# A change to a kernel

A Trainium2 kernel in raw Bass. Each change is traced through the code before it is run; then its result is given, and at the end why.

## The inputs

From the reference program:

~~~python
kernel_name = 'mk_decoder_postln_d2_seqx_r8_7b1a79'
~~~

The reference program's inputs, by name, type and shape:

~~~text
x: float32 [32, 128, 128]
ctx_1024: float32 [32, 77, 128]
fside_Bx16xSxS2_0: float32 [32, 16, 128, 77]
fside_SxS2_0: float32 [128, 77]
mask_BxS2_bf0: bool [32, 77]
L0_attn_wq: float32 [128, 128]
L0_attn_wk: float32 [128, 128]
L0_attn_wv: float32 [128, 128]
L0_attn_wo: float32 [128, 128]
L0_xattn_Wq1: float32 [8, 128, 16]
L0_xattn_Wk1: float32 [8, 128, 16]
L0_xattn_Wv1: float32 [8, 128, 16]
L0_xattn_Wo1: float32 [128, 128]
L0_xattn_Wq2: float32 [8, 128, 16]
L0_xattn_Wk2: float32 [8, 128, 16]
L0_xattn_Wv2: float32 [8, 128, 16]
L0_xattn_Wo2: float32 [128, 128]
L0_xattn_E1: float32 [64, 128]
L0_xattn_D1: float32 [128, 64]
L0_xattn_E2: float32 [64, 128]
L0_xattn_D2: float32 [128, 64]
L0_xattn_g1: float32 [128]
L0_xattn_b1: float32 [128]
L0_xattn_g2: float32 [128]
L0_xattn_b2: float32 [128]
L0_xattn_g3: float32 [128]
L0_xattn_b3: float32 [128]
L0_ffn_router_w: float32 [8, 128]
L0_ffn_router_bias: float32 [8]
L0_ffn_sw1: float32 [128, 256]
L0_ffn_sw3: float32 [128, 256]
L0_ffn_sw2: float32 [256, 128]
L0_ffn_ew1: float32 [8, 128, 128]
L0_ffn_ew2: float32 [8, 128, 128]
L1_attn_ln_w: float32 [128]
L1_attn_ln_b: float32 [128]
L1_attn_W_in: float32 [128, 512]
L1_attn_conv_w: float32 [256, 1, 4]
L1_attn_conv_b: float32 [256]
L1_attn_W_xproj: float32 [256, 40]
L1_attn_W_dt: float32 [8, 256]
L1_attn_b_dt: float32 [256]
L1_attn_A_log: float32 [256, 16]
L1_attn_D_param: float32 [256]
L1_attn_W_out: float32 [256, 128]
L1_xattn_Wq: float32 [128, 128]
L1_xattn_bq: float32 [128]
L1_xattn_Wk: float32 [128, 128]
L1_xattn_bk: float32 [128]
L1_xattn_Wv: float32 [128, 128]
L1_xattn_bv: float32 [128]
L1_xattn_Wo: float32 [128, 128]
L1_xattn_bo: float32 [128]
L1_ffn_gate_W: float32 [8, 128]
L1_ffn_W_gate: float32 [8, 512, 128]
L1_ffn_W_up: float32 [8, 512, 128]
L1_ffn_W_down: float32 [8, 128, 512]
~~~

## The kernel

This version passes the check below. Parts that the changes do not touch are left out, as marked.

~~~python
from contextlib import ExitStack
import concourse.bass as bass
import numpy as np
from concourse import mybir
F32 = mybir.dt.float32
BF16 = mybir.dt.bfloat16
ALU = mybir.AluOpType
ACT = mybir.ActivationFunctionType
AX_X = mybir.AxisListType.X
P = 128
B = 32
D = 128
GB = 4
NG = B // GB
T = GB * P
S2 = 77
EPS = 1e-5
BIG = 1e30
UPTO = 6
class Core:
    def __init__(self, nc, ctx, dram):
        self.nc, self.ctx, self.dram, self.phase = nc, ctx, dram, []
    def sb(self, name, shape, dt=F32, ctx=None):
        return (ctx or self.ctx).enter_context(self.nc.sbuf_tensor(name, shape, dt))
    def sem(self, name):
        return self.ctx.enter_context(self.nc.semaphore(name))
    def sems(self, prefix, names):
        made = {n: self.nc.alloc_semaphore(name=prefix + n) for n in names.split()}
        self.phase += made.values()
        return made
    def end_phase(self, ctx):
        ctx.close()
        self.nc.clear_and_free_semaphores(self.phase)
        self.nc.all_engine_barrier()
        self.phase = []
def group(c, g):
    return c.X[:, bass.ds(g * GB, GB), :]
def flat(ap):
    return ap.rearrange("p b d -> p (b d)")
def ln_stats(dve, nc, src, ln, s, n):
    for b in range(GB):
        ins = nc.vector.bn_stats(ln["st"][:, b, :], src[:, b, :])
    dve.drain()
    for b in range(GB):
        ins = nc.vector.bn_aggr(ln["mv"][:, b, :], ln["st"][:, b, :])
    ins.then_inc(s["mv"], 1)
def ln_rstd(pool, nc, ln, s, n):
    pool.wait_ge(s["mv"], n)
    nc.gpsimd.tensor_tensor(ln["lv"][:, :], ln["mv"][:, :, 1], ln["eps"][:, :], ALU.add).then_inc(s["lv"], 1)
    pool.wait_ge(s["lv"], n)
    nc.gpsimd.tensor_tensor(ln["rs"][:, :], ln["lv"][:, :], ln["half"][:, :], ALU.pow).then_inc(s["rs"], 1)
def ln_apply(dve, nc, out, src, ln, s, n, done):
    dve.wait_ge(s["rs"], n)
    for b in range(GB):
        ins = nc.vector.tensor_scalar(out[:, b, :], src[:, b, :], ln["mv"][:, b, 0:1], ln["rs"][:, b:b + 1],
# ... lines 56 to 62 stand in the diff
    HU = 8
    UN = 2 * GB
    VB = HG * (32 + DH)
    SCALE = DH ** -0.5
    s = c.sems(tag, "xs xTp xT kp rot q k bd vp v z s_ready mx ma d e sm rr ex rTp ptp pt o_ready oT yp yr y2 xw cs cTp cT am rc amg " + LN_SEMS)
    ctx = ExitStack()
    sb = lambda n, sh, dt=F32: c.sb(tag + n, sh, dt, ctx)
    Xs = sb("Xs", [P, GB, D])
    xT = sb("xT", [D, T])
    qT = sb("qT", [D, 2, T])
    kT = sb("kT", [D, GB, KL])
    BD = sb("BD", [D, 2, HG, GB, KL])
    V = sb("V", [KL, 2, GB * 4, VB])
    R = sb("R", [D, 4, T])
    DD = sb("DD", [P, 2, HU, KL])
    E = sb("E", [P, 2, HU, KL])
    PT = sb("PT", [KL, 2, HU, P])
    mx = sb("mx", [P, 2, HU])
    sm = sb("sm", [P, GB * H])
    rr = sb("rr", [P, GB * H])
    rx = sb("rx", [P, GB, D])
    rT = sb("rT", [D, T])
    one = sb("one", [P, 1])
    oT = sb("oT", [D, T])
    Y = sb("Y", [P, GB, D])
    if cross:
        Cs = sb("Cs", [S2, GB, D])
        cT = sb("cT", [D, GB, S2])
        am8 = sb("am8", [P, S2])
        padr = sb("padr", [P, B, S2])
        am = sb("am", [P, 2, GB, S2])
    ln = c.ln
    AUX, OUT = 7, 6
    def bank(i, rows=P, n=512):
        return PS[0:rows, i, 0:n]
    def scores(gp):
        return PS[:, gp, 0:HG * KL].rearrange("p (j k) -> p j k", j=HG)
    def units(hf):
        return PS[:, 2 * hf:2 * hf + 2, 0:HG * KL].rearrange("p i (j k) -> p i j k", j=HG)
    def schedule(eng, prelude, body):
        prelude()
        with eng.Fori(0, NG // 2 - 1) as i:
            body(i * 2, 0, 2)
            body(i * 2 + 1, 1, 2)
        body(NG - 2, 0, 1)
        body(NG - 1, 1, 0)
# ... lines 109 to 114 stand in the diff
                    sp.wait_ge(s["cTp"], g)
                    sp.dma_start(Cs[:, :, :], c.dram["ctx"][:, bass.ds(g * GB, GB), :]).then_inc(s["cs"], 16)
        @block.gpsimd
        def _(pool):
            def rows(g):
                nc.gpsimd.tensor_copy(Xs[:, :, :], group(c, g)).then_inc(s["xs"], 1)
            def keys(g, par):
                if cross:
                    nc.gpsimd.tensor_tensor(am[:, par], padr[:, bass.ds(g * GB, GB), :], am8[:, :].rearrange("p (o k) -> p o k", o=1).to_broadcast([P, GB, S2]), ALU.add).then_inc(s["amg"], 1)
                    pool.wait_ge(s["k"], g + 1)
                else:
                    pool.wait_ge(s["rot"], g * 4 + 2)
                    nc.gpsimd.tensor_tensor(flat(kT[:, :, :]), R[:, 0, :], R[:, 1, :], ALU.add).then_inc(s["k"], 1)
                    pool.wait_ge(s["k"], g + 1)
                for j in range(HG):
                    nc.gpsimd.tensor_tensor(flat(BD[:, par, j]), flat(kT[:, :, :]), W["hmask"][:, j:j + 1].to_broadcast([D, GB * KL]), ALU.mult).then_inc(s["bd"], 1)
                if not cross:
                    pool.wait_ge(s["rot"], g * 4 + 4)
                    nc.gpsimd.tensor_tensor(qT[:, par, :], R[:, 2, :], R[:, 3, :], ALU.add).then_inc(s["q"], 1)
            def prelude():
                nc.gpsimd.memset(one[:, :], 1.0).then_inc(s["z"], 1)
                nc.gpsimd.memset(V[:, :, :, :], 0.0).then_inc(s["z"], 1)
                pool.wait_ge(s["z"], 1)
                if xsem is not None:
                    pool.wait_ge(xsem, 16)
                rows(0)
                pool.wait_ge(wsem, wcount)
                if cross:
                    nc.gpsimd.tensor_scalar(am8[:, :], W["amask"][:, :], float(np.sqrt(DH)), 0.0, ALU.mult, ALU.add).then_inc(s["am"], 1)
                    nc.gpsimd.tensor_scalar(padr[:, :, :], W["pad"][:, :, :], -BIG, 0.0, ALU.mult, ALU.add).then_inc(s["am"], 1)
                    pool.wait_ge(s["am"], 2)
                keys(0, 0)
                if xsem is not None:
                    pool.wait_ge(xsem, 32)
                pool.wait_ge(s["xTp"], 1)
                rows(1)
            def body(g, par, left):
                if left:
                    if left == 2:
                        pool.wait_ge(s["xTp"], g + 2)
                        rows(g + 2)
                    keys(g + 1, 1 - par)
                pool.wait_ge(s["rr"], g + 1)
                nc.gpsimd.tensor_tensor(rx[:, :, :].rearrange("p b (h d) -> p (b h) d", d=DH), rr[:, :].rearrange("p (m o) -> p m o", o=1).to_broadcast([P, GB * H, DH]),
                                        one[:, :].rearrange("p (m o) -> p m o", o=1).to_broadcast([P, GB * H, DH]), ALU.mult).then_inc(s["ex"], 1)
                ln_rstd(pool, nc, ln, s, g + 1)
            schedule(pool, prelude, body)
        @block.scalar
        def _(act):
            def exps(g, u):
                act.wait_ge(s["d"], g * UN + u + 1)
                nc.scalar.activation(E[:, u % 2], DD[:, u % 2], ACT.Exp, scale=SCALE).then_inc(s["e"], 1)
            def x_transposed(g):
                act.wait_ge(s["xTp"], g + 1)
                nc.scalar.copy(xT[:, :], bank(AUX)).then_inc(s["xT"], 1)
            def values(g, par):
                act.wait_ge(s["vp"], g + 1)
                nc.scalar.copy(V[:, par].rearrange("p m (j c) -> p m j c", c=32 + DH)[:, :, :, 0:DH], bank(AUX).rearrange("p (m j d) -> p m j d", j=HG, d=DH)).then_inc(s["v"], 1)
            def context(g):
                act.wait_ge(s["cTp"], g + 1)
                nc.scalar.copy(flat(cT[:, :, :]), bank(AUX, D, GB * S2)).then_inc(s["cT"], 1)
            def keys(g):
                act.wait_ge(s["kp"], g * 2 + 1)
                act.wait_ge(s["bd"], g * HG)
                nc.scalar.activation(flat(kT[:, :, :]), bank(AUX, D, GB * S2), ACT.Identity, bias=W["bk"][:, 0:1]).then_inc(s["k"], 1)
            def queries(g, par):
                act.wait_ge(s["kp"], g * 2 + 2)
                nc.scalar.activation(qT[:, par, :], bank(AUX), ACT.Identity, bias=W["bq"][:, 0:1]).then_inc(s["q"], 1)
            def first_keys():
                act.wait_ge(s["kp"], 1)
                nc.scalar.activation(flat(kT[:, :, :]), bank(AUX, D, GB * S2), ACT.Identity, bias=W["bk"][:, 0:1]).then_inc(s["k"], 1)
            def slot(g, u, left):
                act.wait_ge(s["ptp"], g * UN + u + 1)
                act.wait_ge(s["o_ready"], g * UN + (u if u else 0))
                nc.scalar.copy(PT[:, u % 2], PS[0:KL, 4:6, :].rearrange("p i (h q) -> p (i h) q", q=P)).then_inc(s["pt"], 1)
                if u + 1 < UN or left:
                    act.wait_ge(s["sm"], g * UN + u)
                    exps(g + (u + 1) // UN, (u + 1) % UN)
            def prelude():
                act.wait_ge(wsem, wcount)
                act.sem_inc(s["o_ready"], 1)
                act.wait_ge(s["z"], 2)
                x_transposed(0)
                if cross:
                    context(0)
                    first_keys()
                    queries(0, 0)
                else:
                    values(0, 0)
                exps(0, 0)
                act.wait_ge(s["ptp"], 1)
                nc.scalar.copy(PT[:, 0], PS[0:KL, 4:6, :].rearrange("p i (h q) -> p (i h) q", q=P)).then_inc(s["pt"], 1)
                exps(0, 1)
                x_transposed(1)
            def body(g, par, left):
                for u in range(1, UN):
                    slot(g, u, left)
                    if left:
                        if cross:
                            if u == 1:
                                context(g + 1)
                            if u == 2:
                                keys(g + 1)
                            if u == 3:
                                queries(g + 1, 1 - par)
                        elif u == 5:
                            values(g + 1, 1 - par)
                if left:
                    slot(g + 1, 0, left)
                if left == 2:
                    x_transposed(g + 2)
            schedule(act, prelude, body)
        @block.vector
        def _(dve):
            def less_max(g, par, u):
                hf, b = u % 2, u // 2
                at = g * UN + u + 1
                d = DD[:, u % 2].rearrange("p (i j) k -> p i j k", i=2)
                m = mx[:, u % 2, :].rearrange("p (i j) -> p i j", i=2)
                mb = mx[:, u % 2, :].rearrange("p (i j o) -> p i j o", i=2, o=1).to_broadcast([P, 2, HG, KL])
                dve.wait_ge(s["s_ready"], at)
                if not (isinstance(g, int) and g == 0 and u < 2):
                    dve.wait_ge(s["e"], at - 2)
                if cross:
                    if u == 0:
                        dve.wait_ge(s["amg"], g + 1)
                    amb = am[:, par, b, :].rearrange("p (i j k) -> p i j k", i=1, j=1).to_broadcast([P, 2, HG, KL])
                    nc.vector.tensor_tensor(d, units(hf), amb, ALU.add).then_inc(s["ma"], 1)
                    dve.wait_ge(s["ma"], at)
                    nc.vector.tensor_reduce(m, d, AX_X, ALU.max).then_inc(s["mx"], 1)
                    dve.wait_ge(s["mx"], at)
                    nc.vector.tensor_tensor(d, d, mb, ALU.subtract).then_inc(s["d"], 1)
                else:
                    nc.vector.tensor_reduce(m, units(hf), AX_X, ALU.max).then_inc(s["mx"], 1)
                    dve.wait_ge(s["mx"], at)
                    nc.vector.tensor_tensor(d, units(hf), mb, ALU.subtract).then_inc(s["d"], 1)
            def sums(g, u):
                dve.wait_ge(s["e"], g * UN + u + 1)
                nc.vector.tensor_reduce(sm[:, u * HU:(u + 1) * HU], E[:, u % 2], AX_X, ALU.add).then_inc(s["sm"], 1)
            def rotate(g, i):
                f4 = W["cos" if i % 2 == 0 else "sin"][:, :].rearrange("p (o k) -> p o k", o=1).to_broadcast([D, GB, P])
                t4 = lambda ap: ap.rearrange("p (b k) -> p b k", b=GB)
                dve.wait_ge(s["kp"], g * 4 + i + 1)
                nc.vector.tensor_tensor(t4(R[:, i, :]), t4(bank(AUX)), f4, ALU.mult).then_inc(s["rot"], 1)
            def values(g, par):
                dve.wait_ge(s["vp"], g + 1)
                for b in range(GB):
                    ins = nc.vector.tensor_tensor(V[:, par, 4 * b:4 * b + 4].rearrange("p m (j c) -> p m j c", c=32 + DH)[:, :, :, 0:DH],
                                                  PS[0:KL, AUX, b * D:(b + 1) * D].rearrange("p (m j d) -> p m j d", j=HG, d=DH),
                                                  W["bv"][0:KL, :].rearrange("p (m j d) -> p m j d", j=HG, d=DH), ALU.add)
                ins.then_inc(s["v"], 1)
            def prelude():
                dve.wait_ge(wsem, wcount)
                dve.wait_ge(s["z"], 2)
                if xsem is not None:
                    dve.wait_ge(xsem, 32)
                if cross:
                    values(0, 0)
                else:
                    for i in range(4):
                        rotate(0, i)
                less_max(0, 0, 0)
                less_max(0, 0, 1)
                sums(0, 0)
            def body(g, par, left):
                for u in range(1, UN):
                    sums(g, u)
                    if u == UN - 1:
                        dve.wait_ge(s["sm"], g * UN + UN)
                        nc.vector.reciprocal(rr[:, :], sm[:, :]).then_inc(s["rr"], 1)
                    if u + 1 < UN:
                        less_max(g, par, u + 1)
                    elif left:
                        less_max(g + 1, 1 - par, 0)
                    if left:
                        if cross:
                            if u == 4:
                                values(g + 1, 1 - par)
                        elif u <= 4:
                            rotate(g + 1, u - 1)
                dve.wait_ge(s["rTp"], g + 1)
                nc.vector.tensor_copy(rT[:, :], bank(AUX)).then_inc(s["rc"], 1)
                dve.wait_ge(s["rc"], g + 1)
                dve.wait_ge(s["o_ready"], g * UN + UN + 1)
                nc.vector.tensor_tensor(oT[:, :], bank(OUT), rT[:, :], ALU.mult).then_inc(s["oT"], 1)
                if left:
                    less_max(g + 1, 1 - par, 1)
                    dve.wait_ge(s["rr"], g + 1)
                    sums(g + 1, 0)
                dve.wait_ge(s["yp"], g + 1)
                nc.vector.tensor_tensor(flat(Y[:, :, :]), bank(AUX), flat(group(c, g)), ALU.add).then_inc(s["yr"], 1)
                dve.wait_ge(s["yr"], g + 1)
                if cross:
                    nc.vector.tensor_tensor(Y[:, :, :], Y[:, :, :], W["bo"][:, :].rearrange("p (o d) -> p o d", o=1).to_broadcast([P, GB, D]), ALU.add).then_inc(s["y2"], 1)
                    dve.wait_ge(s["y2"], g + 1)
                ln_stats(dve, nc, Y, ln, s, g + 1)
                ln_apply(dve, nc, group(c, g), Y, ln, s, g + 1, s["xw"])
            schedule(dve, prelude, body)
        @block.tensor
        def _(pe):
            def transpose_x(g):
                pe.wait_ge(s["xs"], g + 1)
                for b in range(GB):
                    ins = nc.tensor.transpose(PS[:, AUX, b * P:(b + 1) * P], Xs[:, b, :], c.identf[:, :])
                ins.then_inc(s["xTp"], 1)
            def transpose_context(g):
                pe.wait_ge(s["cs"], g * 16 + 16)
                pe.wait_ge(s["xT"], g + 1)
                for b in range(GB):
                    ins = nc.tensor.transpose(PS[0:D, AUX, b * S2:(b + 1) * S2], Cs[:, b, :], c.identf[0:S2, 0:S2])
                ins.then_inc(s["cTp"], 1)
            def project(g, i):
                if cross:
                    if i == 0:
                        pe.wait_ge(s["cT"], g + 1)
                        nc.tensor.matmul(bank(AUX, D, GB * S2), W["wk"][:, :], flat(cT[:, :, :]), start=True, stop=True).then_inc(s["kp"], 1)
                    else:
                        pe.wait_ge(s["k"], g + 1)
                        nc.tensor.matmul(bank(AUX), W["wq"][:, :], xT[:, :], start=True, stop=True).then_inc(s["kp"], 1)
                else:
                    if i == 0:
                        pe.wait_ge(s["xT"], g + 1)
                    else:
                        pe.wait_ge(s["rot"], g * 4 + i)
                    nc.tensor.matmul(bank(AUX), W[("wk", "wkp", "wq", "wqp")[i]][:, :], xT[:, :], start=True, stop=True).then_inc(s["kp"], 1)
            def project_values(g):
                if cross:
                    pe.wait_ge(s["q"], g + 1)
                else:
                    pe.wait_ge(s["rot"], g * 4 + 4)
                for b in range(GB):
                    src = cT[:, b, :] if cross else xT[:, b * P:(b + 1) * P]
                    ins = nc.tensor.matmul(PS[0:KL, AUX, b * D:(b + 1) * D], src, W["wv"][:, :], start=True, stop=True)
                ins.then_inc(s["vp"], 1)
            def score(g, par, u):
                hf, b = u % 2, u // 2
                if u == 0:
                    pe.wait_ge(s["q"], g + 1)
                    pe.wait_ge(s["bd"], g * HG + HG)
                if not (isinstance(g, int) and g == 0 and u < 2):
                    pe.wait_ge(s["d"], g * UN + u - 1)
                for gp in (2 * hf, 2 * hf + 1):
                    r = slice(32 * gp, 32 * gp + 32)
                    ins = nc.tensor.matmul(scores(gp), qT[r, par, b * P:(b + 1) * P], BD[r, par, :, b, :], start=True, stop=cross)
                if not cross:
# ... lines 360 to 378 left out
            def prelude():
                pe.wait_ge(wsem, wcount)
                transpose_x(0)
                if cross:
                    transpose_context(0)
                for i in range(2 if cross else 4):
# ... lines 385 to 392 left out
            def body(g, par, left):
                for u in range(1, UN):
# ... lines 395 to 400 left out
                    if left:
                        if cross:
# ... lines 403 to 436 left out
def linear_attention_block(c, W, wsem, wcount, out):
    nc, X, PS = c.nc, c.X, c.PS
# ... lines 439 to 443 left out
    s = {k: c.sems(f"x{k}_", step + LN_SEMS) for k in (1, 2)}
# ... lines 445 to 469 left out
    with nc.Block() as block:
        @block.sync
        def _(sp):
            sp.dma_start(Cs[:, :, :], c.dram["ctx"][:, 0:GB, :]).then_inc(cs, 16)
            with sp.Fori(1, NG) as g:
                sp.wait_ge(cTp, g)
                sp.dma_start(Cs[:, :, :], c.dram["ctx"][:, bass.ds(g * GB, GB), :]).then_inc(cs, 16)
        @block.gpsimd
        def _(pool):
            nc.gpsimd.tensor_copy(Y[:, :, :], X[:, 0:GB, :]).then_inc(ys, 1)
# ... lines 480 to 498 left out
        def _(act):
            act.wait_ge(wsem, wcount)
# ... lines 501 to 523 left out
        def _(dve):
            dve.wait_ge(wsem, wcount)
# ... lines 526 to 579 left out
        def _(pe):
            pe.wait_ge(wsem, wcount)
# ... lines 582 to 645 left out
def top2(dve, nc, sel, t, s, base):
    n = sel.shape[1]
# ... lines 648 to 655 left out
    for src, oh in ((sel, t["oh1"]), (t["sel2"][:, :, :], t["oh2"])):
# ... lines 657 to 661 left out
        if oh is t["oh1"]:
            step(nc.vector.scalar_tensor_tensor(t["sel2"][:, :, :], oh[:, :, :], -BIG, src, ALU.mult, ALU.add))
TOP2 = 11
def routed_ffn(c, W, wsem, wcount, out):
    nc, X, PS = c.nc, c.X, c.PS
# ... lines 667 to 689 left out
    with nc.Block() as block:
        @block.gpsimd
        def _(pool):
            nc.gpsimd.tensor_copy(Xs[:, :, :], X[:, 0:GB, :]).then_inc(s["xs"], 1)
# ... lines 694 to 699 left out
        def _(act):
            act.wait_ge(wsem, wcount)
# ... lines 702 to 714 left out
        def _(dve):
            dve.wait_ge(wsem, wcount)
# ... lines 717 to 764 left out
        def _(pe):
            pe.wait_ge(wsem, wcount)
# ... lines 767 to 804 left out
def state_space(c, W, wsem, wcount, out):
    nc, X, PS = c.nc, c.X, c.PS
    CH, NS, DC = 2, 16, 4
    NI = NS * CH
    s = c.sems("m_", "A xp0 z0 n xnp xnT xp xpc z ez zr sz cv eu ur u dtp dtr bcp hi r sp dv ab e w l t cc m dt du "
                     "B C dA dBu h Cs hC yacc y1 y2 yp r2 x " + LN_SEMS + " ist imv ilv irs")
# ... lines 811 to 832 left out
    ln, iln = c.ln, {k: (c.sb("m_i" + k, v.shape, F32, ctx) if k not in ("half", "eps") else v) for k, v in c.ln.items()}
    bank = lambda i, r=P: PS[0:r, i, :]
    bl = lambda ap: ap.rearrange("p (b l) -> p b l", b=GB)
    with nc.Block() as block:
        @block.gpsimd
        def _(pool):
# ... lines 839 to 854 left out
        def _(act):
            act.wait_ge(wsem, wcount)
# ... lines 857 to 896 left out
        def _(dve):
            dve.wait_ge(wsem, wcount)
            dve.wait_ge(s["xp0"], 1)
            dve.wait_ge(s["z0"], 1)
            with dve.Fori(0, NG) as g:
# ... lines 902 to 925 left out
                nc.vector.tensor_copy(hi[32:64, :], R[32:64, :]).then_inc(s["sp"], 1)
                nc.vector.tensor_copy(hi[64:96, :], R[64:96, :]).then_inc(s["sp"], 1)
                dve.wait_ge(s["sp"], g * 3 + 2)
                nc.vector.tensor_tensor(R[64:96, :], R[64:96, :], hi[64:96, :], ALU.subtract).then_inc(s["r"], 1)
                dve.wait_ge(s["r"], g * 2 + 2)
                nc.vector.tensor_copy(hi[64:96, :], R[64:96, :]).then_inc(s["sp"], 1)
# ... lines 932 to 941 left out
                for i in range(NI):
                    n, ch = i // CH, i % CH
                    dve.wait_ge(s["B"], g * NS + (n + 1))
# ... lines 945 to 964 left out
        def _(pe):
            pe.wait_ge(wsem, wcount)
            with pe.Fori(0, NG) as g:
# ... lines 968 to 988 left out
                pe.wait_ge(s["sp"], g * 3 + 3)
                pe.wait_ge(s["sz"], g + 1)
                def spread(n):
# ... lines 992 to 994 left out
                    nc.tensor.matmul(bank(1 + n % 2), W["sel"][:, n, :], hi[:, :], start=True, stop=True).then_inc(s["B"], 1)
# ... lines 996 to 1011 left out
def context_attention(c, W, wsem, wcount, out):
    attention(c, "k_", True, W, wsem, wcount)
PHASES[5] = context_attention
def sinkhorn_ffn(c, W, wsem, wcount, out):
    nc, X, PS = c.nc, c.X, c.PS
# ... lines 1017 to 1022 left out
    XT = sb("XT", [D, B, P])
    comb = sb("comb", [P, B, NE])
# ... lines 1025 to 1029 left out
    LA = rb("LA", [P, B, NE])
    E = rb("E", [P, B, NE])
    rm = rb("rm", [P, B])
    rs = rb("rs", [P, B])
    rl = rb("rl", [P, B])
# ... lines 1035 to 1040 left out
    for n in ("key", "sel2", "oh1", "oh2"):
        t[n] = rb(n, [P, B, NE])
    rows = lambda ap: ap.rearrange("p (b o) -> p b o", o=1).to_broadcast([P, B, NE])
    cols = lambda ap: ap.rearrange("p (o e) -> p o e", o=1).to_broadcast([P, B, NE])
    byexp = lambda ap: ap.rearrange("p b e -> p e b")
    with nc.Block() as block:
        @block.gpsimd
        def _(pool):
            nc.gpsimd.tensor_copy(Xs[:, 0], X[:, 0:GB, :]).then_inc(s["xs"], 1)
# ... lines 1050 to 1053 left out
        def _(act):
# ... lines 1055 to 1070 left out
        def _(dve):
            dve.wait_ge(wsem, wcount)
# ... lines 1073 to 1103 left out
            for k, oh in enumerate((t["oh1"], t["oh2"])):
                nc.vector.tensor_tensor(oh[:, :, :], oh[:, :, :], E[:, :, k:k + 1].to_broadcast([P, B, NE]), ALU.mult).then_inc(s["w"], 1)
# ... lines 1106 to 1108 left out
        def _(pe):
            pe.wait_ge(wsem, wcount)
# ... lines 1111 to 1133 left out
    with nc.Block() as block:
        @block.sync
        def _(sp):
            with sp.Fori(0, NG) as g:
                sp.wait_ge(s["x"], g + 1)
                sp.dma_start(out[bass.ds(g * GB, GB), :, :].rearrange("b p d -> p b d"), group(c, g)).then_inc(s["out"], 16)
            sp.wait_ge(s["out"], 16 * NG)
        @block.gpsimd
        def _(pool):
# ... lines 1143 to 1145 left out
        def _(act):
# ... lines 1147 to 1150 left out
                        act.wait_ge(s["h"], g * NF + (i - 1))
                    nc.scalar.activation(Sg[:, i % 2, :], bank(i % 2), ACT.Silu).then_inc(s["sg"], 1)
        @block.vector
        def _(dve):
            dve.sem_inc(s["acc"], 1)
            with dve.Fori(0, NG) as g:
                def add(e):
                    dve.wait_ge(s["ey"], g * NE + (e + 1))
                    dve.wait_ge(s["acc"], g * NE + (e + 1))
                    for b in range(GB):
                        prior = Acc[:, b, :] if e else X[:, bass.ds(g * GB + b, 1), :].rearrange("p o d -> p (o d)")
                        ins = nc.vector.scalar_tensor_tensor(Acc[:, b, :], PS[:, 4 + e % 2, b * D:(b + 1) * D], wg[:, 0, b, e:e + 1], prior, ALU.mult, ALU.add)
                    ins.then_inc(s["acc"], 1)
                nc.vector.tensor_copy(wg[:, 0], comb[:, bass.ds(g * GB, GB), :]).then_inc(s["w"], 1)
                dve.wait_ge(s["w"], g + 6)
                for i in range(NF):
                    e = i // FC
                    dve.wait_ge(s["sg"], g * NF + (i + 1))
                    dve.wait_ge(s["up"], g * NF + (i + 1))
                    if e >= 2:
                        dve.wait_ge(s["ey"], g * NE + (e - 1))
                    nc.vector.tensor_tensor(Hh[:, e % 2, i % FC, :], bank(2 + i % 2), Sg[:, i % 2, :], ALU.mult).then_inc(s["h"], 1)
                    if i % FC == FC - 1 and e >= 1:
                        add(e - 1)
                add(NE - 1)
                dve.wait_ge(s["acc"], g * NE + (NE + 1))
                ln_stats(dve, nc, Acc, ln, sl, g + 1)
                ln_apply(dve, nc, group(c, g), Acc, ln, sl, g + 1, s["x"])
        @block.tensor
        def _(pe):
            with pe.Fori(0, NG) as g:
                rhs = XT[:, bass.ds(g * GB, GB), :].rearrange("p b d -> p (b d)")
                def down(e):
                    pe.wait_ge(s["h"], g * NF + FC * (e + 1))
                    pe.wait_ge(s["acc"], g * NE + (e if e >= 2 else 1))
                    for b in range(GB):
                        for f in range(FC):
                            ins = nc.tensor.matmul(PS[:, 4 + e % 2, b * D:(b + 1) * D], Hh[:, e % 2, f, b * P:(b + 1) * P], W["wd"][:, e, f, :], start=(f == 0), stop=(f == FC - 1))
                    ins.then_inc(s["ey"], 1)
                for i in range(NF):
                    e, f = i // FC, i % FC
                    if i >= 2:
                        pe.wait_ge(s["h"], g * NF + (i - 1))
                    nc.tensor.matmul(bank(i % 2), W["wg"][:, e, f * P:(f + 1) * P], rhs, start=True, stop=True).then_inc(s["gp"], 1)
                    nc.tensor.matmul(bank(2 + i % 2), W["wu"][:, e, f * P:(f + 1) * P], rhs, start=True, stop=True).then_inc(s["up"], 1)
                    if f == 0 and e >= 1:
                        down(e - 1)
                down(NE - 1)
    c.end_phase(ctx)
PHASES[6] = sinkhorn_ffn
def plan_weights():
    return {
        1: {"wq": [D, D], "wqp": [D, D], "wk": [D, D], "wkp": [D, D], "wv": [D, D], "wo": [D, D],
            "cos": [D, P], "sin": [D, P], "hmask": [D, 4], "cmask": ([P, P], BF16)},
        2: {"wq1": [D, D], "wkv1": [D, 2, D], "wo1": [D, 2, 2, D], "wq2": [D, D], "wkv2": [D, 2, D], "wo2": [D, 2, 2, D],
            "e1": [D, 64], "d1": [64, D], "e2": [D, 64], "d2": [64, D], "bdm": [D, D], "qmask": ([P, D], BF16),
            "g1": [P, D], "b1": [P, D], "g2": [P, D], "b2": [P, D], "g3": [P, D], "b3": [P, D]},
        3: {"rw": [D, 8], "rb": [P, 8], "idx": [P, 8], "sw1": [D, 256], "sw3": [D, 256], "sw2": [P, 2, D], "ew1": [D, 8, P], "ew2": [P, 8, D]},
        4: {"lnw": [D, 1], "lnb": [D, 1], "win": [D, 512], "cw": [P, 2, 4], "cb": [P, 2], "wxd": [P, 2, 8], "wxb": [P, 2, 96], "wdt": [8, 256],
            "bdt": [P, 2], "alog": [P, 2, 16], "dp": [P, 2], "wout": [P, 2, D], "sel": ([96, 32, P], BF16)},
        5: {"wq": [D, D], "wk": [D, D], "wv": [D, D], "wo": [D, D], "bq": [D, 1], "bk": [D, 1], "bv": [P, D], "bo": [P, D],
            "hmask": [D, 4], "amask": [P, S2], "pad": ([P, B, S2], mybir.dt.uint8)},
        6: {"gw": [D, 8], "idx": [P, 8], "ones": [P, P], "wg": [D, 8, 512], "wu": [D, 8, 512], "wd": [P, 8, 4, D]},
    }
def program(nc, dram, out):
    ctx = ExitStack()
    with ctx:
        c = Core(nc, ctx, dram)
        c.X = c.sb("X", [P, B, D])
        c.identf = c.sb("identf", [P, P])
        c.identb = c.sb("identb", [P, P], BF16)
        c.ln = {"st": c.sb("ln_st", [P, GB, 6]), "mv": c.sb("ln_mv", [P, GB, 2]), "lv": c.sb("ln_lv", [P, GB]),
                "rs": c.sb("ln_rs", [P, GB]), "half": c.sb("ln_half", [P, GB]), "eps": c.sb("ln_eps", [P, GB])}
        c.PS = ctx.enter_context(nc.psum_tensor("PS", [P, 8, 512], F32))
        plan = {ph: ws for ph, ws in plan_weights().items() if ph <= UPTO}
        Ws, sem, count = {}, {}, {}
        for ph, ws in plan.items():
            Ws[ph] = {}
            for n, sh in ws.items():
                sh, dt = sh if isinstance(sh, tuple) else (sh, F32)
                Ws[ph][n] = c.sb(f"w{ph}_{n}", sh, dt)
            sem[ph] = c.sem(f"weights{ph}")
            count[ph] = 16 * len(ws)
# ... lines 1234 to 1258 stand in the diff
        if UPTO < 6:
            s_out = c.sem("stored")
            with nc.Block() as block:
                @block.sync
                def _(sp):
                    sp.dma_start(out.rearrange("b p d -> p b d"), c.X[:, :, :]).then_inc(s_out, 16)
                    sp.wait_ge(s_out, 16)
def layout(a):
    f = np.float32
    bf = mybir.dt.np(BF16)
    w = {}
    w["x"] = a["x"].transpose(1, 0, 2)
    w["ctx"] = a["ctx_1024"].transpose(1, 0, 2)
    w["identf"] = np.eye(P, dtype=f)
    w["identb"] = np.eye(P).astype(bf)
    swap = np.arange(D) ^ 1
    w["w1_wq"], w["w1_wk"], w["w1_wv"], w["w1_wo"] = (a["L0_attn_" + n].T for n in ("wq", "wk", "wv", "wo"))
    w["w1_wqp"], w["w1_wkp"] = a["L0_attn_wq"].T[:, swap], a["L0_attn_wk"].T[:, swap]
    freqs = (f(1.0) / f(10000.0) ** (np.arange(0, 8, 2, dtype=f) / f(8))).astype(f)
    ang = np.outer(np.arange(P, dtype=f), freqs).astype(f)
    i = (np.arange(D) % 8) // 2
    w["w1_cos"] = np.cos(ang)[:, i].T.astype(f)
    w["w1_sin"] = (np.sin(ang)[:, i].T * np.where(np.arange(D) % 2, 1, -1)[:, None]).astype(f)
    w["w1_hmask"] = (np.arange(D)[:, None] % 32 // 8 == np.arange(4)[None, :]).astype(f)
    w["w1_cmask"] = np.where(np.arange(P)[None, :] > np.arange(P)[:, None], -BIG, 0.0).astype(bf)
    order = np.array([4 * (i % 2) + i // 2 for i in range(8)])
    head = lambda m: m[order].transpose(1, 0, 2).reshape(D, D)
    for k in (1, 2):
        w[f"w2_wq{k}"] = head(a[f"L0_xattn_Wq{k}"])
        w[f"w2_wkv{k}"] = np.stack([head(a[f"L0_xattn_Wk{k}"]), head(a[f"L0_xattn_Wv{k}"])], 1)
        wo = a[f"L0_xattn_Wo{k}"].T.reshape(4, 2, 16, D)
        z = np.zeros((4, 2, 16, 2, 2, D), f)
        for hl in (0, 1):
            for t in (0, 1):
                z[:, hl, :, hl, t, :] = wo[:, t]
        w[f"w2_wo{k}"] = z.reshape(D, 2, 2, D)
    w["w2_e1"], w["w2_d1"], w["w2_e2"], w["w2_d2"] = (a["L0_xattn_" + n].T for n in ("E1", "D1", "E2", "D2"))
    w["w2_bdm"] = (np.arange(D)[:, None] // 16 == np.arange(D)[None, :] // 16).astype(f)
    tok = np.arange(P) % 16 * 8 + np.arange(P) // 16
    w["w2_qmask"] = np.where(np.arange(D)[None, :] % 16 > tok[:, None], -BIG, 0.0).astype(bf)
    for n in ("g1", "b1", "g2", "b2", "g3", "b3"):
        w["w2_" + n] = np.tile(a["L0_xattn_" + n], (P, 1))
    w["w3_rw"] = a["L0_ffn_router_w"].T
    w["w3_rb"] = np.tile(a["L0_ffn_router_bias"], (P, 1))
    w["w3_idx"] = np.tile(np.arange(8, 0, -1, dtype=f), (P, 1))
    w["w3_sw1"], w["w3_sw3"] = a["L0_ffn_sw1"], a["L0_ffn_sw3"]
    w["w3_sw2"] = a["L0_ffn_sw2"].reshape(2, P, D).transpose(1, 0, 2)
    w["w3_ew1"], w["w3_ew2"] = a["L0_ffn_ew1"].transpose(1, 0, 2), a["L0_ffn_ew2"].transpose(1, 0, 2)
    ch = lambda m: m.reshape(2, P, -1).transpose(1, 0, 2)
    w["w4_lnw"], w["w4_lnb"] = a["L1_attn_ln_w"][:, None], a["L1_attn_ln_b"][:, None]
    w["w4_win"], w["w4_wdt"] = a["L1_attn_W_in"], a["L1_attn_W_dt"]
    w["w4_cw"] = ch(a["L1_attn_conv_w"])
    w["w4_cb"], w["w4_bdt"], w["w4_dp"] = (ch(a["L1_attn_" + n])[:, :, 0] for n in ("conv_b", "b_dt", "D_param"))
    w["w4_alog"], w["w4_wout"] = ch(a["L1_attn_A_log"]), ch(a["L1_attn_W_out"])
    wx = ch(a["L1_attn_W_xproj"])
    w["w4_wxd"], w["w4_wxb"] = wx[:, :, 0:8], np.tile(wx[:, :, 8:40], (1, 1, 3))
    w["w4_sel"] = np.broadcast_to((np.arange(96)[:, None] % 32 == np.arange(32)[None, :])[:, :, None], (96, 32, P)).astype(bf)
    for n in ("q", "k", "v", "o"):
        w["w5_w" + n] = a["L1_xattn_W" + n].T
    w["w5_bq"], w["w5_bk"] = a["L1_xattn_bq"][:, None], a["L1_xattn_bk"][:, None]
    w["w5_bv"], w["w5_bo"] = np.tile(a["L1_xattn_bv"], (P, 1)), np.tile(a["L1_xattn_bo"], (P, 1))
    w["w5_hmask"], w["w5_amask"] = w["w1_hmask"], a["fside_SxS2_0"]
    w["w5_pad"] = np.broadcast_to(a["mask_BxS2_bf0"][None], (P, B, S2))
    w["w6_gw"], w["w6_idx"], w["w6_ones"] = a["L1_ffn_gate_W"].T, w["w3_idx"], np.ones((P, P), f)
    w["w6_wg"], w["w6_wu"] = (a["L1_ffn_W_" + n].transpose(2, 0, 1) for n in ("gate", "up"))
    w["w6_wd"] = a["L1_ffn_W_down"].transpose(2, 0, 1).reshape(4, P, 8, D).transpose(1, 2, 0, 3)
    return w
def kernel(**inputs):
    import concourse.bacc as _bacc
    from concourse.bass_utils import run_bass_kernel_spmd as _run
    a = {k: np.asarray(v) for k, v in inputs.items()}
    lay = layout(a)
    need = ["x", "ctx", "identf", "identb"] + [f"w{ph}_{n}" for ph, ws in plan_weights().items() for n in ws]
    nc = _bacc.Bacc("TRN2", target_bir_lowering=False, num_devices=1)
    arrays, dram = {}, {}
    for name in need:
        v = np.ascontiguousarray(lay[name])
        arrays[f"in_{name}"] = v
        dram[name] = nc.dram_tensor(f"in_{name}", v.shape, mybir.dt.from_np(v.dtype), kind="ExternalInput").ap()
    out = nc.dram_tensor("out_0_dram", (B, P, D), F32, kind="ExternalOutput").ap()
    program(nc, dram, out)
    r = _run(nc, [arrays], core_ids=[0])
    return r.results[0]["out_0_dram"]
~~~

## The check

Each version is built for the chip and then run in the instruction-level simulator with its race detector on. The run must end, and the outputs must be finite and agree with the reference within bounds. A version can fail by a data race, a semaphore race, a deadlock, NaN or inf, wrong values, a read of memory that it has not written, or a refusal by the build. The simulator fills memory that was never written with NaN and refuses most reads of bytes that still belong to an earlier tile.

## Change 1, to the kernel above

~~~diff
--- before.py
+++ after.py
@@ -56,7 +56,7 @@
                                       ALU.subtract, ALU.mult)
     ins.then_inc(done, 1)
 LN_SEMS = "st mv lv rs"
-def attention(c, tag, cross, W, wsem, wcount, xsem=None):
+def attention(c, tag, cross, W, wsem, wcount, xsem=None, loads=None):
     nc, X, PS = c.nc, c.X, c.PS
     H, DH, HG = 16, 8, 4
     KL = S2 if cross else P
@@ -109,6 +109,8 @@
     with nc.Block() as block:
         @block.sync
         def _(sp):
+            if loads is not None:
+                loads(sp)
             if cross:
                 sp.dma_start(Cs[:, :, :], c.dram["ctx"][:, 0:GB, :]).then_inc(s["cs"], 16)
                 with sp.Fori(1, NG) as g:
@@ -1234,25 +1236,26 @@
         s_x = c.sem("x_loaded")
         s_set = c.sem("constants_set")
         count[1] += 32
+        def load(sp, ph):
+            for n, t in Ws[ph].items():
+                full = tuple(slice(None) for _ in t.shape)
+                sp.dma_start(t[full], dram[f"w{ph}_{n}"]).then_inc(sem[ph], 16)
+        def later_loads(sp):
+            sp.dma_start(c.X[:, GB:B, :], dram["x"][:, GB:B, :]).then_inc(s_x, 16)
+            for ph in list(plan)[1:]:
+                load(sp, ph)
         with nc.Block() as block:
             @block.sync
             def _(sp):
                 sp.dma_start(c.X[:, 0:GB, :], dram["x"][:, 0:GB, :]).then_inc(s_x, 16)
                 sp.dma_start(c.identf[:, :], dram["identf"]).then_inc(sem[1], 16)
                 sp.dma_start(c.identb[:, :], dram["identb"]).then_inc(sem[1], 16)
-                for ph, ws in Ws.items():
-                    for n, t in ws.items():
-                        full = tuple(slice(None) for _ in t.shape)
-                        sp.dma_start(t[full], dram[f"w{ph}_{n}"]).then_inc(sem[ph], 16)
-                    if ph == 1:
-                        sp.wait_ge(sem[1], count[1])
-                        sp.wait_ge(s_x, 16)
-                        sp.dma_start(c.X[:, GB:B, :], dram["x"][:, GB:B, :]).then_inc(s_x, 16)
+                load(sp, 1)
             @block.vector
             def _(dve):
                 nc.vector.memset(c.ln["eps"][:, :], EPS)
                 nc.vector.memset(c.ln["half"][:, :], -0.5).then_inc(s_set, 1)
-        attention(c, "a_", False, Ws[1], sem[1], count[1], s_x)
+        attention(c, "a_", False, Ws[1], sem[1], count[1], s_x, later_loads)
         if UPTO >= 2:
             for ph in range(2, UPTO + 1):
                 PHASES[ph](c, Ws[ph], sem[ph], count[ph], out)
~~~

### Trace

1. The diff, hunk by hunk.
 - Signature: `attention` gains `loads=None`.
 - Sync block of `attention`: `if loads is not None: loads(sp)` runs before the `cross` branch. It touches the SP queue of that phase.
 - Program, helpers: `load(sp, ph)` issues one DMA per weight into `Ws[ph]`, each adding 16 to `sem[ph]`. `later_loads(sp)` issues the DMA into `c.X[:, GB:B, :]`, adding 16 to `s_x`, then the weights of phases 2 to 6.
 - First block: the old loop is replaced by `load(sp, 1)`. Two waits go with it: `sp.wait_ge(sem[1], count[1])` and `sp.wait_ge(s_x, 16)`.
 - Call: `attention(..., s_x, later_loads)`.
 No buffer, bank or shape changes.

2. Weight semaphore of phase 1. Increments: 2 identity DMAs and 10 weights (`wq wqp wk wkp wv wo cos sin hmask cmask`), 12 × 16 = 192. `count[1]` is 160 + 32 = 192. Every printed wait is `wait_ge(wsem, wcount)` with 192, the full total. Several DMAs are in flight on it, but only the sum of all can meet the wait, so partial completions do no harm. This holds as before.

3. Weight semaphores of phases 2 to 6. `list(plan)[1:]` with `UPTO = 6` is [2, 3, 4, 5, 6], so each set is loaded once. For phase 2 that is 20 tensors and `count[2]` is 320. The printed waits of later phases ask for the full `wcount`. The tiles come from `c.sb` in the outer context, allocated before `attention` opens its own `ExitStack`, so the DMAs do not land in the phase's scratch. `end_phase` clears only `self.phase`, filled by `sems`. `sem[ph]` and `s_x` come from `c.sem`, so no clear meets an increment still in flight. Closed by `self.phase += made.values()`, which stands only in `sems`.

4. Do readers of `X[:, GB:B]` wait for the moved load? Pool: `pool.wait_ge(xsem, 32)` stands before `rows(1)`, and rows(2) and later follow on the same engine. Vector: `dve.wait_ge(xsem, 32)` stands in its prelude, ahead of `group(c, g)` reads and the `ln_apply` writes. 32 is the full sum of both `s_x` DMAs. So groups 1 to 7 are covered.

5. Is the deadlock question open? SP in the attention block waits on nothing for `cross=False` before or in `loads`, and pool's `keys(0, 0)` needs only projections of group 0 before asking for 32. The second X DMA is the first instruction of `later_loads`. No cycle arises.

6. The first X load. Writers and increments of `s_x`:
 - DMA A, first block: `X[:, 0:GB, :]`, +16.
 - DMA B, attention block: `X[:, GB:B, :]`, +16.
 Waits on `s_x`: pool 16, pool 32, vector 32.
 In the old code SP executed `sp.wait_ge(s_x, 16)` before issuing B. At that time only A could have incremented, so value 16 meant A alone was complete, and pool's wait at 16 had a single meaning.

7. What orders B after A's completion now? SP issues A, `identf`, `identb` and ten weights, then reaches the end of the block with no wait on any semaphore. The boundary between blocks may synchronise the engines, but no printed line there waits on `s_x` or `sem[1]`. A rendezvous of sequencers after issuing a DMA is not a DMA completion. SP then enters the attention block and issues B at once. The scheduler of vector memsets and `s_set` concerns no DMA.

8. Does the shared SP queue order the two? The Trainium skill, in its page on DMA, says that completion is not FIFO per issuing engine and that each of up to 16 engines posts its own +1. It warns in particular that two DMAs in flight on one semaphore let a wait for the earlier one pass by counting the later one's early completions. A and B both have 128 partitions outermost, so each uses 16 engines. With A at 15 of 16 and B at 1, `s_x` reads 16 while one engine's share of A is missing. The strongly ordered increment helps only within one SDMA engine and not across the sixteen.

9. The wait that can be met that way. Pool's prelude: memset `one`, memset `V`, `wait_ge(s["z"], 1)`, then `pool.wait_ge(xsem, 16)`, then `rows(0)`, copying `group(c, 0)` into `Xs`. `wait_ge(wsem, wcount)` comes after `rows(0)`. No earlier wait on pool covers A. So the wait at 16 has two possible sets of increments: all of A, or a mixture of A and B. On the bad mixture, `rows(0)` also reads bytes of X that are still being written.

10. Might timing hide it? The V memset is long, and A was issued first with twelve small DMAs between it and B, so in most runs A lands first and values come out right. That does not order anything: the rule is about possible increments, and a detector on semaphores follows the ordering, not the clock.

11. Constants `eps` and `half`. The first block is now shorter, so is the read by pool in `ln_rstd` still ordered? It follows `pool.wait_ge(s["mv"], n)`, whose increment is by `bn_aggr` on vector after `dve.drain()`, later on the same engine than both memsets. The drain empties the engine, so the memsets are complete. This closes.

12. Readers of `identf` and `identb` on the tensor engine: it passes `pe.wait_ge(wsem, wcount)` before `transpose_x(0)`. Closed. The second call of `attention`, from `context_attention`, passes neither `xsem` nor `loads`, so it issues nothing extra.

13. Weighing. One fault stands: the removed `sp.wait_ge(s_x, 16)` leaves DMA A and DMA B both in flight on `s_x` while pool waits for 16. It is met at pool's prelude, at the wait itself. The possible data race on `X[:, 0:GB]` is its consequence and comes an instruction later. The forecast is a semaphore race on `x_loaded`. The remaining doubt is whether the simulator's detector treats two DMAs of one queue as ordered, or whether the block boundary waits for outstanding DMAs.

Verdict before the run: it fails with a semaphore race (chance of passing: 13 in 100).

### Result

The version failed with a semaphore race.

~~~text
SemaphoreRace: Pool (I-148) waits for semaphore $106 x_loaded >= 16, which can be met by SP (I-52) (incremented it to 16) and also by SP (I-85) (incremented it to 32): on hardware the wait may pass after either.
~~~

## Trying a fix

Steps 6 to 9 of the trace found this fault. I-52 is the load of `c.X[:, 0:GB, :]` on SP, which takes `x_loaded` to 16; I-85 is the load of `c.X[:, GB:B, :]`, which takes it to 32; I-148 is Pool's `pool.wait_ge(xsem, 16)`. The repair must order I-85 after I-52's completion.

~~~diff
--- before.py
+++ after.py
@@ -1242,4 +1242,5 @@
                 sp.dma_start(t[full], dram[f"w{ph}_{n}"]).then_inc(sem[ph], 16)
         def later_loads(sp):
+            sp.wait_ge(s_x, 16)
             sp.dma_start(c.X[:, GB:B, :], dram["x"][:, GB:B, :]).then_inc(s_x, 16)
             for ph in list(plan)[1:]:
~~~

SP now issues the second load only after seeing all 16 of the first, so the second increment is ordered after the one that Pool's wait counts. At the new wait nothing else can have raised `s_x`, and its producer is already issued, so no deadlock follows. The waits for 32 and for the full `wcount` stay exact. The small remaining risk is another hidden ordering that the dropped `sp.wait_ge(sem[1], count[1])` supplied; every printed reader has its own wait. Chance of passing: 95 in 100.

The patched version passed the check.

The pass confirms that the new wait in `later_loads` closes the race; the patched version was not run on a chip. It cures the fault by restoring the wait that the change removed, and the move of the loads stays. It gives up issuing the second load and the weights of phases 2 to 6 before the first load has landed. The same wait at the end of SP's part of the first block would also order the two loads. The sentence above that the repair must order I-85 after I-52's completion is too strict: an increment of I-85 that is ordered after Pool's wait for 16 would be safe too, and so would a semaphore of its own for the second load, with the waits for 32 changed to match.

## Why change 1 failed

The deciding rule stands in the Trainium skill's DMA page: completion is not FIFO per issuing engine, so on a shared semaphore 15 increments of the first DMA and one of the second also make 16. Before the change SP's own wait for 16 kept the second load from being issued until the first had landed.

A run on a chip could give wrong values, for `rows(0)` could copy unfinished bytes of `X` into `Xs`.

The trace in hindsight. The forecast before the run was right. Steps 6 to 9 decided it. Step 3 is false in "For phase 2 that is 20 tensors and `count[2]` is 320": the plan lists 6 + 6 + 6 = 18 tensors, so `count[2]` is 288. Its conclusion survives, as the count comes from `len(ws)`. Step 5 is false where it says that `keys(0, 0)` needs only projections of group 0 before Pool asks for 32: it waits for `s["rot"]`, which vector raises in `rotate` only after its own `dve.wait_ge(xsem, 32)`. Its conclusion survives, as SP in the attention block issues the second load without waiting for anything that Pool or vector does in that block. The result settles both doubts left in step 13: the detector orders the two loads neither by their common SP queue nor by the block boundary. The possible data race on `X[:, 0:GB]` in step 13 follows from the same wait; in the patched version it is gone, as only the first load can have met 16 before SP issues the second.

To carry over. When a change removes a wait between two DMAs that increment one semaphore, check each wait below the full total: increments of the later DMA may now meet it, even with both on one queue. Where one can be met that way, order the second DMA after the first one's full count or after the wait that counts it, or give each DMA a semaphore of its own.
